# A change to a kernel

A Trainium2 kernel in raw Bass. Each change is traced through the code before it is run; then its result is given, and at the end why.

## The inputs

From the reference program:

~~~python
kernel_name = 'mk_adj_preln_d1_adj_768_d8fa71'
_drawn_inputs = setup_inputs
def setup_inputs(seed: int = 0):
    np.random.seed(seed)
    _w = jnp.asarray
    def _rec_inputs():
        import jax
        import jax.numpy as jnp
        _gk = jax.random.key(seed)
        x = -0.0004039 + 1 * jax.random.normal(jax.random.fold_in(_gk, 1), (128, 64, 768), jnp.float32)
        _w = (1.0 + jnp.arange(64, dtype=jnp.float32)) ** -0.5
        _w = _w / _w.mean()
        _pij = jnp.clip(0.125 * _w[:, None] * _w[None, :], 0.0, 1.0)
        _a = jax.random.uniform(jax.random.fold_in(_gk, 2), (128, 64, 64)) < _pij
        _af = _a.astype(jnp.float32)
        adj = _af
        return x, adj
    x, adj = _rec_inputs()
    def _L0_gnn_setup():
        import jax, jax.numpy as jnp
        import numpy as np
        B, S, H, L = (32, 512, 768, 2)
        def _layer_norm(z, a, b, eps=0.001):
            mu = jnp.mean(z, axis=-1, keepdims=True)
            sigma = jnp.std(z, axis=-1, keepdims=True, ddof=1)
            return (z - mu) / (sigma + eps) * a + b
        key = jax.random.key(seed)
        ks = jax.random.split(key, 6)
        hidden_state = jax.random.normal(ks[0], (B, S, H), dtype=jnp.float32)
        adjacency_matrix = (jax.random.uniform(ks[1], (B, S, S)) < 0.2).astype(jnp.float32)
        W_left = 0.05 * jax.random.normal(ks[2], (L, H, H), dtype=jnp.float32)
        W_right = 0.05 * jax.random.normal(ks[3], (L, H, H), dtype=jnp.float32)
        W_lin = 0.05 * jax.random.normal(ks[4], (L, H, H), dtype=jnp.float32)
        b_lin = jnp.zeros((L, H), dtype=jnp.float32)
        ln_a = jnp.ones((L, H), dtype=jnp.float32)
        ln_b = jnp.zeros((L, H), dtype=jnp.float32)
        return {'hidden_state': hidden_state, 'adjacency_matrix': adjacency_matrix, 'W_left': W_left, 'W_right': W_right, 'W_lin': W_lin, 'b_lin': b_lin, 'ln_a': ln_a, 'ln_b': ln_b}
    _L0_gnn_all = _L0_gnn_setup()
    _L0_gnn_in = {k: v for k, v in _L0_gnn_all.items() if k in ('W_left', 'W_right', 'W_lin', 'b_lin', 'ln_a', 'ln_b', )}
    del _L0_gnn_all
    return {
        "x": x,
        "adj": adj,
        "L0_gnn_W_left": _L0_gnn_in["W_left"],
        "L0_gnn_W_right": _L0_gnn_in["W_right"],
        "L0_gnn_W_lin": _L0_gnn_in["W_lin"],
        "L0_gnn_b_lin": _L0_gnn_in["b_lin"],
        "L0_gnn_ln_a": _L0_gnn_in["ln_a"],
        "L0_gnn_ln_b": _L0_gnn_in["ln_b"],
    }
def setup_inputs(seed=0):
    import zlib
    import numpy as np
    out = dict(_drawn_inputs(seed))
    spreads = {'L0_gnn_b_lin': (0.0, 0.1), 'L0_gnn_ln_a': (1.0, 0.2), 'L0_gnn_ln_b': (0.0, 0.1)}
    factors = {}
    for name, (base, spread) in spreads.items():
        noise = np.random.default_rng([zlib.crc32(name.encode()), seed]).standard_normal(out[name].shape)
        drawn = base * np.exp(spread * noise) if base else spread * noise
        out[name] = jnp.asarray(drawn.astype(out[name].dtype))
    for name, factor in factors.items():
        out[name] = (out[name] * factor).astype(out[name].dtype)
    return out
~~~

## The kernel

This version passes the check below. Parts that the changes do not touch are left out, as marked.

~~~python
from contextlib import ExitStack
import concourse.bass as bass
from concourse import mybir
P = 128
F32 = mybir.dt.float32
F16 = mybir.dt.float16
ALU = mybir.AluOpType
ACT = mybir.ActivationFunctionType
W_SCALE = 2.0 ** 6
ATT_SCALE = 2.0 ** 11
LN_X_EPS = 1e-5
LN_EPS = 1e-3
DEN_EPS = 1e-10
def wait(eng, sem, count):
    if isinstance(count, int) and count <= 0:
        return
    eng.wait_ge(sem, count)
def build(nc, x, adj, adjt, wt, b_lin, ln_a, ln_b, out):
    GRAPHS, S, _ = adj.shape
    H = x.shape[1]
    K = H // P
    HALF = H // 2
    PAIRS = 4
    ROWS = PAIRS * P
    GG = 2 * PAIRS
    NGROUP = GRAPHS // GG
    ITER = NGROUP // 2
    TEMPER_INV = 1.0 / float(H) ** 0.5
    STD_FIX = (H / (H - 1.0)) ** 0.5
    MB = 2 * K
    VH = 2 * PAIRS
    X_STEP = 7
    WCH = 6 * K
    WSLOT = 4
    with ExitStack() as ctx:
        def sb(name, shape, dt=F32):
            return ctx.enter_context(nc.sbuf_tensor(name, shape, dt))
        def sem(name):
            return ctx.enter_context(nc.semaphore(name))
        w_hi = [sb(f"w_hi{m}", [P, K, H], F16) for m in range(6)]
        w_lo = [sb(f"w_lo{m}", [P, K, H], F16) for m in range(6)]
        ht_hi = [sb(f"ht_hi{i}", [P, K, ROWS], F16) for i in range(2)]
        ht_lo = [sb(f"ht_lo{i}", [P, K, ROWS], F16) for i in range(2)]
# ... lines 44 to 49 left out
        norm_rows = [sb(f"norm_rows{i}", [P, H]) for i in range(2)]
        res_rows = [sb(f"res_rows{i}", [P, H]) for i in range(2)]
        x_in = [sb(f"x_in{i}", [P, H]) for i in range(2)]
        h_hi = [sb(f"h_hi{i}", [P, H], F16) for i in range(2)]
        h_lo = [sb(f"h_lo{i}", [P, H], F16) for i in range(2)]
# ... lines 55 to 70 left out
        x_var = sb("x_var", [P, PAIRS])
        x_scale = sb("x_scale", [P, PAIRS])
        x_bias = sb("x_bias", [P, PAIRS])
        c_bn = sb("c_bn", [P, PAIRS, 2, 6])
        c_mv = sb("c_mv", [P, PAIRS, 2])
        c_sd = sb("c_sd", [P, PAIRS])
        c_den = sb("c_den", [P, PAIRS])
        c_scale = sb("c_scale", [P, PAIRS])
        carrier = sb("carrier", [P, 1])
        c_bias = sb("c_bias", [P, PAIRS])
        w_stage = [t[:] for t in (res_rows[0], res_rows[1], norm_rows[0], norm_rows[1])]
        for t in (v_hi, v_lo):
            halves = t[:].rearrange("p a h -> p (a h)").bitcast(F32)
            w_stage += [halves[:, 0:H], halves[:, H:2 * H]]
        x_stage = []
        for t in (ht_hi[1], ht_lo[1]):
            halves = t[:].rearrange("p a h -> p (a h)").bitcast(F32)
            x_stage += [halves[:, 0:H], halves[:, H:2 * H]]
        ps_w = [ctx.enter_context(nc.psum_tensor(f"ps_w{i}", [P, 512], F32)) for i in range(4)]
        ps_s = ctx.enter_context(nc.psum_tensor("ps_s", [P, GG, S], F32))
        ps_s_flat = ps_s[:].rearrange("p g r -> p (g r)")
        ps_x = ctx.enter_context(nc.psum_tensor("ps_x", [P, 512], F32))
        ps_c = [ctx.enter_context(nc.psum_tensor(f"ps_c{i}", [P, 512], F32)) for i in range(2)]
# ... lines 94 to 110 left out
        s_x_bias = sem("x_bias_done")
        s_x_norm = sem("x_norm_done")
# ... lines 113 to 137 left out
        s_c_scale = sem("c_scale_done")
        s_c_bias = sem("c_bias_done")
        s_norm = sem("norm_done")
        s_na = sem("norm_times_a_done")
        s_nb = sem("norm_plus_b_done")
        s_h_hi = sem("h_hi_done")
        s_h_lo = sem("h_lo_done")
        s_final = sem("final_done")
        s_ht = [sem(f"ht_in{i}") for i in range(2)]
        s_carrier = sem("sync_carrier")
        def all_units(eng, unit):
            unit(0, 0)
            with eng.Fori(0, ITER - 1) as i:
                unit(1, i)
                unit(2, i)
                unit(3, i)
                unit(0, i + 1)
            unit(1, ITER - 1)
            unit(2, ITER - 1)
            unit(3, ITER - 1)
        def has_context(pos, it):
            return not (pos == 0 and isinstance(it, int) and it == 0)
        def transposes(pos):
            return pos in (1, 2)
        def finals(pos, it):
            return pos in (0, 3) and has_context(pos, it)
        def is_last(pos, it):
            return pos == 3 and isinstance(it, int) and it == ITER - 1
        def last_banks(p):
            return (ps_c[0], ps_c[1]) if p % 2 == 0 else (ps_s_flat, ps_x)
        def final_group(pos, it):
            return 2 * it if pos == 3 else 2 * it - 1
        def prepares(pos, it):
            return pos == 0 or (pos == 3 and not (isinstance(it, int) and it == ITER - 1))
        def prepared_group(pos, it):
            return 2 * it + 1 if pos == 0 else 2 * it + 2
        w_slot = [c % (2 * WSLOT) if c < 4 * WSLOT else c % WSLOT for c in range(WCH)]
        w_before = [max([b for b in range(c) if w_slot[b] == w_slot[c]], default=-1) for c in range(WCH)]
        w_turn = [1 if c < WSLOT else w_slot[WSLOT:c + 1].count(w_slot[c]) for c in range(WCH)]
        w_in = s_w_first + [s_w[w_slot[c]] for c in range(WSLOT, WCH)]
        def load_weights(eng, c):
            wait(eng, s_w_lo, w_before[c] + 1)
            m, k = c // K, c % K
            eng.dma_start(w_stage[w_slot[c]], wt[m, k * P:(k + 1) * P, :]).then_inc(w_in[c], 16)
        def first_unit_chunks(step):
            before = lambda i: 2 * K + i + min(max(i - 4, 0), 4)
            return list(range(before(step), before(step + 1))) if 0 <= step < MB + VH else []
        assert sum(len(first_unit_chunks(i)) for i in range(MB + VH)) == WCH - 2 * K
        FIRST_ORDER = [(0, 0), (1, 0)]
        for o in range(K - 2):
            FIRST_ORDER += [(o, 1), (o + 2, 0)]
        FIRST_ORDER += [(K - 2, 1), (K - 1, 1)]
        def m_block(first, j):
            if not first:
                return j // 2, j % 2, ps_w[j % 4], j + 1
            o, side = FIRST_ORDER[j]
            return o, side, (ps_w + ps_c)[o] if side == 0 else ps_w[o % 2], K * side + o + 1
        def m_read(first, o, side):
            return FIRST_ORDER.index((o, side)) + 1 if first else 2 * o + side + 1
        block = ctx.enter_context(nc.Block())
        @block.sync
        def _(sp):
            def load_x(g, n, q):
                wait(sp, s_h_lo, PAIRS * (n + 1) + max(q - 1, 0))
                sp.dma_start(x_in[q % 2][:], x[bass.ds(g * ROWS + q * P, P), :]).then_inc(s_x_in[q % 2], 16)
            def load_res(G, p):
                wait(sp, s_out[p % 2], 32 * G + 16 * (p // 2))
                sp.dma_start(res_rows[p % 2][:], x[bass.ds(G * ROWS + p * P, P), :]).then_inc(s_res_in[p % 2], 16)
            def store(G, p):
                wait(sp, s_final, PAIRS * G + p + 1)
                sp.dma_start(out[bass.ds(G * ROWS + p * P, P), :], res_rows[p % 2][:]).then_inc(s_out[p % 2], 16)
            def transpose(u, p):
                for src, dst in ((h_hi, ht_hi), (h_lo, ht_lo)):
                    sp.dma_start_transpose(dst[u % 2][:, :, p * P:(p + 1) * P], src[p % 2][:]
                                           ).then_inc(s_ht[p % 2], 16)
            def transpose_next(pos, it, p):
                n = 4 * it + pos
                sp.wait_ge(s_h_lo, PAIRS * (n + 1) + p + 1)
                sp.sem_inc(s_carrier, 1)
                if p == 0 and has_context(pos, it):
                    sp.wait_ge(s_v, VH * n)
                    sp.sem_inc(s_carrier, 1)
                transpose(pos + 1, p)
            def load_adj(pos, it):
                n = 4 * it + pos
                g = 2 * it + pos % 2
                wait(sp, s_um, n)
                sp.dma_start(mask[0:S, :, :], adjt[bass.ds(g * GG, GG), :, :].rearrange("g j i -> j g i")
                             ).then_inc(s_adj_in, 16)
                sp.dma_start(mask[S:P, :, :], adj[bass.ds(g * GG, GG), :, :].rearrange("g j i -> j g i")
                             ).then_inc(s_adj_in, 16)
                wait(sp, s_e, 2 * n)
                of_pair = adjt[bass.ds(g * GG, GG), :, :].rearrange("(p s) j i -> s j p i", s=2)
                for s in range(2):
                    sp.dma_start(adj_e[s * S:(s + 1) * S, :, :], of_pair[s]).then_inc(s_adje_in, 16)
            def unit(pos, it):
                load_adj(pos, it)
                fin, pre = finals(pos, it), prepares(pos, it)
                G, g = final_group(pos, it), prepared_group(pos, it)
                n = 4 * it + pos
                if transposes(pos):
                    for p in range(PAIRS):
                        transpose_next(pos, it, p)
                if pre:
                    load_x(g, n, 0)
                    load_x(g, n, 1)
                if fin:
                    if pos == 3:
                        wait(sp, s_w_lo, WCH)
                    load_res(G, 0)
                    load_res(G, 1)
                    store(G, 0)
                    load_res(G, 2)
                    store(G, 1)
                    load_res(G, 3)
                    store(G, 2)
                    store(G, 3)
                if pre:
                    for p in range(PAIRS):
                        transpose_next(pos, it, p)
                        if p + 2 < PAIRS:
                            load_x(g, n, p + 2)
            for q in range(PAIRS):
                sp.dma_start(x_stage[q], x[q * P:(q + 1) * P, :]).then_inc(s_x0_in[q], 16)
                if q % 2 == 1:
                    for c in range(q - 1, q + 1):
                        load_weights(sp, c)
            for p in range(PAIRS):
                sp.wait_ge(s_h_lo, p + 1)
                transpose(0, p)
            for l in range(2):
                sp.dma_start(b_lin_bc[l][:], b_lin[l:l + 1, :].broadcast_to([P, H])).then_inc(s_const, 16)
                sp.dma_start(a_bc[l][:], ln_a[l:l + 1, :].broadcast_to([P, H])).then_inc(s_const, 16)
                sp.dma_start(b_bc[l][:], ln_b[l:l + 1, :].broadcast_to([P, H])).then_inc(s_const, 16)
            all_units(sp, unit)
            G = NGROUP - 1
            load_res(G, 0)
            load_res(G, 1)
            for p in range(PAIRS):
# ... lines 277 to 279 left out
            for i in range(2):
                wait(sp, s_out[i], 32 * NGROUP)
        @block.gpsimd
        def _(pool):
            steps = [0]
            def finish(ins):
                steps[0] += 1
                ins.then_inc(s_setup, 1)
                pool.wait_ge(s_setup, steps[0])
            finish(nc.gpsimd.memset(half_pow[:], 0.5))
            finish(nc.gpsimd.memset(neg_half_pow[:], -0.5))
            finish(nc.gpsimd.memset(tri[:], 1.0))
            finish(nc.gpsimd.affine_select(out=tri[0:S, :], in_=tri[0:S, :], compare_op=ALU.is_ge, fill=0.0,
                                           base=0, pattern=[[-1, S]], channel_multiplier=1))
            finish(nc.gpsimd.affine_select(out=tri[S:P, :], in_=tri[S:P, :], compare_op=ALU.is_gt, fill=0.0,
                                           base=0, pattern=[[1, S]], channel_multiplier=-1))
            finish(nc.gpsimd.memset(block_ones[:], 0.0))
            finish(nc.gpsimd.memset(block_ones[0:S, 0:S], 1.0))
            finish(nc.gpsimd.memset(block_ones[S:P, S:P], 1.0))
            def x_stats(g, q):
                pool.wait_ge(s_x_var, PAIRS * g + q + 1)
                nc.gpsimd.tensor_tensor(x_scale[:, q:q + 1], x_var[:, q:q + 1], neg_half_pow[:], ALU.pow
                                        ).then_inc(s_x_scale, 1)
            def context_stats(c, p):
                pool.wait_ge(s_c_mv, c + 1)
                nc.gpsimd.tensor_tensor(c_sd[:, p:p + 1], c_mv[:, p, 1:2], half_pow[:], ALU.pow).then_inc(s_c_sd, 1)
            prepared = [None] * WCH
            for q in range(PAIRS):
                prepared[first_unit_chunks(X_STEP + 2 * q)[0] + WSLOT - 1] = q
            def unit(pos, it):
                n = 4 * it + pos
                pool.wait_ge(s_adj_in, 32 * n + 32)
                nc.gpsimd.tensor_tensor(mask[:], mask[:], tri[:].unsqueeze(1).broadcast_to([P, GG, S]),
                                        ALU.mult).then_inc(s_mask, 1)
                if not has_context(pos, it):
                    for c in range(2 * K, WCH):
                        load_weights(pool, c)
                        if prepared[c] is not None:
                            x_stats(prepared_group(pos, it), prepared[c])
                    return
                for p in range(PAIRS):
                    context_stats(4 * (n - 1) + p, p)
                if prepares(pos, it):
                    for q in range(PAIRS):
                        x_stats(prepared_group(pos, it), q)
            for q in range(PAIRS):
                x_stats(0, q)
            for c in range(WSLOT, 2 * K):
                load_weights(pool, c)
            all_units(pool, unit)
            for p in range(PAIRS):
                context_stats(4 * (4 * ITER - 1) + p, p)
        @block.scalar
        def _(act):
            def split_weights(c):
                m, k = c // K, c % K
                act.wait_ge(w_in[c], 16 * w_turn[c])
                nc.scalar.activation(w_hi[m][:, k, :], w_stage[w_slot[c]], ACT.Copy, scale=W_SCALE
                                     ).then_inc(s_w_hi, 1)
            def x_norm(g, q):
                rows = x_stage[q] if isinstance(g, int) and g == 0 else x_in[q % 2][:]
                act.wait_ge(s_x_bias, PAIRS * g + q + 1)
                nc.scalar.activation(rows, rows, ACT.Relu, scale=x_scale[:, q:q + 1], bias=x_bias[:, q:q + 1]
                                     ).then_inc(s_x_norm, 1)
                return rows
            def h_hi_part(rows, u, p):
                wait(act, s_ht[p % 2], 32 * (2 * u + p // 2))
                nc.scalar.activation(h_hi[p % 2][:], rows, ACT.Relu).then_inc(s_h_hi, 1)
            def x_hi(g, u, q):
                rows = x_norm(g, q)
                act.wait_ge(s_x_norm, PAIRS * g + q + 1)
                h_hi_part(rows, u, q)
            def norm(c, p, slot_wait, banks=ps_c):
                if p >= 2:
                    act.wait_ge(*slot_wait)
                act.wait_ge(s_c_bias, c + 1)
                for i in range(2):
                    ins = nc.scalar.activation(norm_rows[p % 2][:, i * HALF:(i + 1) * HALF], banks[i][:, 0:HALF],
                                               ACT.Identity, scale=c_scale[:, p:p + 1], bias=c_bias[:, p:p + 1])
                ins.then_inc(s_norm, 1)
            def last_norm(p):
                norm(4 * (4 * ITER - 1) + p, p, (s_final, PAIRS * (NGROUP - 1) + p - 1), last_banks(p))
            def prepare(pos, it, step):
                q = (step - X_STEP) // 2
                if prepares(pos, it) and 0 <= q < PAIRS and (step - X_STEP) % 2 == 1:
                    x_hi(prepared_group(pos, it), 4 * it + pos + 1, q)
            def unit(pos, it):
                n = 4 * it + pos
                first = isinstance(it, int) and n == 0
                for j in range(MB):
                    o, side, bank, ended = m_block(first, j)
                    act.wait_ge(s_m, MB * n + ended)
                    if side == 0:
                        wait(act, s_s, K * n + o - 1)
                    nc.scalar.activation(mt_hi[o % 2][:, :, side, :],
                                         bank[:].rearrange("f (g r) -> f g r", r=S), ACT.Copy,
                                         scale=1.0 / W_SCALE).then_inc(s_m_hi, 1)
                    if transposes(pos) and j in (3, 5, 7, 9):
                        p = (j - 3) // 2
                        act.wait_ge(s_nb, 4 * (n - 1) + p + 1)
                        h_hi_part(norm_rows[p % 2][:], n + 1, p)
                    if has_context(pos, it) and j in (2, 4, 6, 8):
                        if pos == 1:
                            act.wait_ge(s_w_lo, WCH)
                        p = j // 2 - 1
                        norm(4 * (n - 1) + p, p,
                             (s_final, PAIRS * final_group(pos, it) + p - 1) if finals(pos, it) else
                             (s_h_lo, PAIRS * (n + 1) + p - 1))
                    prepare(pos, it, j)
                    if first:
                        for c in first_unit_chunks(j):
                            split_weights(c)
                for h in range(VH):
                    act.wait_ge(s_v_sum, VH * n + h + 1)
                    if h == 0:
                        wait(act, s_av, 4 * n)
                    nc.scalar.activation(v_hi[:, h // 2, (h % 2) * HALF:(h % 2 + 1) * HALF], v_sum[h % 2][:],
                                         ACT.Copy).then_inc(s_v_hi, 1)
                    if h == 0:
                        act.wait_ge(s_um, n + 1)
                        nc.scalar.copy(u_shift[0:S, :, :], um[S:P, 0::2, :]).then_inc(s_shift, 1)
                        nc.scalar.copy(u_shift[S:P, :, :], um[0:S, 1::2, :]).then_inc(s_shift, 1)
                        act.wait_ge(s_u, 2 * n + 2)
                        nc.scalar.activation(e_t[:], u_shift[:], ACT.Exp, scale=TEMPER_INV).then_inc(s_exp, 1)
                    prepare(pos, it, MB + h)
                    if first:
                        for c in first_unit_chunks(MB + h):
                            split_weights(c)
                    if is_last(pos, it) and h == VH - 1:
                        last_norm(0)
            x_hi(0, 0, 0)
            split_weights(0)
            x_hi(0, 0, 1)
            split_weights(1)
            x_hi(0, 0, 2)
            split_weights(2)
            x_hi(0, 0, 3)
            split_weights(3)
            for c in range(4, 2 * K):
                split_weights(c)
            act.wait_ge(s_const, 6 * 16)
            all_units(act, unit)
            for p in range(1, PAIRS):
                last_norm(p)
        @block.vector
        def _(dve):
            def carry_wait():
                nc.vector.memset(carrier[:], 0.0)
            def split_weights(c):
                m, k = c // K, c % K
                dve.wait_ge(s_w_hi, c + 1)
                nc.vector.scalar_tensor_tensor(w_lo[m][:, k, :], w_stage[w_slot[c]], W_SCALE, w_hi[m][:, k, :],
                                               ALU.mult, ALU.subtract).then_inc(s_w_lo, 1)
            def x_row_stats(g, q):
                if isinstance(g, int) and g == 0:
                    rows = x_stage[q]
                    dve.wait_ge(s_x0_in[q], 16)
                else:
                    rows = x_in[q % 2][:]
                    dve.wait_ge(s_x_in[q % 2], 32 * g + 16 * (q // 2) - 16)
                for i in range(2):
                    nc.vector.bn_stats(x_bn[:, q, i, :], rows[:, i * HALF:(i + 1) * HALF]).then_inc(s_x_bn, 1)
                dve.wait_ge(s_x_bn, 8 * g + 2 * q + 2)
                carry_wait()
                nc.vector.bn_aggr(x_mv[:, q, :], x_bn[:, q, :, :].rearrange("p a b -> p (a b)")).then_inc(s_x_mv, 1)
                dve.wait_ge(s_x_mv, PAIRS * g + q + 1)
                nc.vector.tensor_scalar(x_var[:, q:q + 1], x_mv[:, q, 1:2], LN_X_EPS, None, ALU.add
                                        ).then_inc(s_x_var, 1)
            def x_shift(g, q):
                dve.wait_ge(s_x_scale, PAIRS * g + q + 1)
                nc.vector.scalar_tensor_tensor(x_bias[:, q:q + 1], x_mv[:, q, 0:1], -1.0, x_scale[:, q:q + 1],
                                               ALU.mult, ALU.mult).then_inc(s_x_bias, 1)
            def h_lo_part(rows, u, p):
                dve.wait_ge(s_h_hi, PAIRS * u + p + 1)
                nc.vector.scalar_tensor_tensor(h_lo[p % 2][:], rows, 0.0, h_hi[p % 2][:],
                                               ALU.max, ALU.subtract).then_inc(s_h_lo, 1)
            def context_stats(c, p, banks=ps_c):
                dve.wait_ge(s_av, c + 1)
                for i in range(2):
                    nc.vector.bn_stats(c_bn[:, p, i, :], banks[i][:, 0:HALF]).then_inc(s_c_bn, 1)
                dve.wait_ge(s_c_bn, 2 * c + 2)
                carry_wait()
                nc.vector.bn_aggr(c_mv[:, p, :], c_bn[:, p, :, :].rearrange("p a b -> p (a b)")).then_inc(s_c_mv, 1)
            def context_scale(c, p):
                dve.wait_ge(s_c_sd, c + 1)
                nc.vector.tensor_scalar(c_den[:, p:p + 1], c_sd[:, p:p + 1], STD_FIX, LN_EPS * ATT_SCALE,
                                        ALU.mult, ALU.add).then_inc(s_c_den, 1)
                dve.wait_ge(s_c_den, c + 1)
                nc.vector.reciprocal(c_scale[:, p:p + 1], c_den[:, p:p + 1]).then_inc(s_c_scale, 1)
                dve.wait_ge(s_c_scale, c + 1)
                nc.vector.scalar_tensor_tensor(c_bias[:, p:p + 1], c_mv[:, p, 0:1], -1.0, c_scale[:, p:p + 1],
                                               ALU.mult, ALU.mult).then_inc(s_c_bias, 1)
            def affine(c, p, layer):
                rows = norm_rows[p % 2]
                dve.wait_ge(s_norm, c + 1)
                nc.vector.tensor_tensor(rows[:], rows[:], a_bc[layer][:], ALU.mult).then_inc(s_na, 1)
                dve.wait_ge(s_na, c + 1)
                nc.vector.tensor_tensor(rows[:], rows[:], b_bc[layer][:], ALU.add).then_inc(s_nb, 1)
            def final(c, G, p):
                affine(c, p, 1)
                res = res_rows[p % 2]
                dve.wait_ge(s_nb, c + 1)
                dve.wait_ge(s_res_in[p % 2], 32 * G + 16 * (p // 2) + 16)
                nc.vector.scalar_tensor_tensor(res[:], norm_rows[p % 2][:], 0.0, res[:], ALU.max, ALU.add
                                               ).then_inc(s_final, 1)
            def v_lo_part(n, h):
                dve.wait_ge(s_v_hi, VH * n + h + 1)
                at = slice((h % 2) * HALF, (h % 2 + 1) * HALF)
                nc.vector.tensor_tensor(v_lo[:, h // 2, at], v_sum[h % 2][:], v_hi[:, h // 2, at], ALU.subtract
                                        ).then_inc(s_v_lo, 1)
            LAST = 4 * (4 * ITER - 1)
            def last_stats(p):
                context_stats(LAST + p, p, last_banks(p))
                context_scale(LAST + p, p)
            def prepare(pos, it, step):
                q, odd = divmod(step - X_STEP, 2)
                if prepares(pos, it):
                    if 1 <= q <= PAIRS and not odd:
                        h_lo_part(x_in[(q - 1) % 2][:], 4 * it + pos + 1, q - 1)
                    if 0 <= q < PAIRS:
                        (x_shift if odd else x_row_stats)(prepared_group(pos, it), q)
            def unit(pos, it):
                n = 4 * it + pos
                layer = pos // 2
                first = isinstance(it, int) and n == 0
                for j in range(MB):
                    o, side, bank, _ = m_block(first, j)
                    dve.wait_ge(s_m_hi, MB * n + j + 1)
                    nc.vector.scalar_tensor_tensor(mt_lo[o % 2][:, :, side, :],
                                                   bank[:].rearrange("f (g r) -> f g r", r=S),
                                                   1.0 / W_SCALE,
                                                   mt_hi[o % 2][:, :, side, :], ALU.mult, ALU.subtract
                                                   ).then_inc(s_m_lo, 1)
                    if has_context(pos, it) and j in (2, 4, 6, 8):
                        context_scale(4 * (n - 1) + j // 2 - 1, j // 2 - 1)
                    if has_context(pos, it) and j in (1, 3, 5, 7):
                        context_stats(4 * (n - 1) + j // 2, j // 2)
                    if transposes(pos) and j in (3, 5, 7, 9):
                        affine(4 * (n - 1) + (j - 3) // 2, (j - 3) // 2, 0)
                    if transposes(pos) and j in (4, 6, 8, 10):
                        p = (j - 4) // 2
                        h_lo_part(norm_rows[p % 2][:], n + 1, p)
                    if finals(pos, it) and j in (3, 5, 7, 9):
                        p = (j - 3) // 2
                        final(4 * (n - 1) + p, final_group(pos, it), p)
                    prepare(pos, it, j)
                    if first:
                        for c in first_unit_chunks(j - 1):
                            split_weights(c)
                for h in range(VH):
                    if h >= 1:
# ... lines 531 to 535 left out
                    if h == 0:
                        dve.wait_ge(s_s, K * n + K)
                        dve.wait_ge(s_mask, n + 1)
                        nc.vector.tensor_tensor(um[:], ps_s[:], mask[:], ALU.mult).then_inc(s_um, 1)
                        for s in range(2):
                            at = slice(s * S, (s + 1) * S)
# ... lines 542 to 544 left out
                    if h == 1:
                        dve.wait_ge(s_exp, n + 1)
                        dve.wait_ge(s_adje_in, 32 * n + 32)
                        nc.vector.tensor_tensor(e_t[:], e_t[:], adj_e[:], ALU.mult).then_inc(s_e, 2)
                    if h == 4:
                        dve.wait_ge(s_den, n + 1)
                        nc.vector.tensor_scalar(den[:], ps_x[:, 0:PAIRS * S].rearrange("p (a b) -> p a b", b=S),
                                                DEN_EPS, None, ALU.add).then_inc(s_den_rd, 1)
                        dve.wait_ge(s_den_rd, n + 1)
                        nc.vector.reciprocal(den[:], den[:]).then_inc(s_recip, 1)
                        dve.wait_ge(s_recip, n + 1)
                        nc.vector.scalar_tensor_tensor(e_t[:], e_t[:], ATT_SCALE, den[:], ALU.mult, ALU.mult
                                                       ).then_inc(s_att, 1)
                        dve.wait_ge(s_att, n + 1)
                        for s in range(2):
                            at = slice(s * S, (s + 1) * S)
                            nc.vector.tensor_copy(att_hi[at, :, at], e_t[at, :, :]).then_inc(s_att_hi, 1)
                        for s in range(2):
                            at = slice(s * S, (s + 1) * S)
                            dve.wait_ge(s_att_hi, 2 * n + 1 + s)
                            nc.vector.tensor_tensor(att_lo[at, :, at], e_t[at, :, :], att_hi[at, :, at],
                                                    ALU.subtract).then_inc(s_att_lo, 1)
                    prepare(pos, it, MB + h)
                    if first:
# ... lines 569 to 573 left out
                if first:
                    for c in first_unit_chunks(MB + VH - 1):
                        split_weights(c)
            nc.vector.memset(att_hi[:], 0.0).then_inc(s_clear, 1)
            nc.vector.memset(att_lo[:], 0.0).then_inc(s_clear, 1)
            dve.wait_ge(s_clear, 2)
            x_row_stats(0, 0)
            x_row_stats(0, 1)
            x_shift(0, 0)
            x_shift(0, 1)
            x_row_stats(0, 2)
            h_lo_part(x_stage[0], 0, 0)
            x_shift(0, 2)
            split_weights(0)
            x_row_stats(0, 3)
            h_lo_part(x_stage[1], 0, 1)
            x_shift(0, 3)
            split_weights(1)
            h_lo_part(x_stage[2], 0, 2)
            split_weights(2)
            h_lo_part(x_stage[3], 0, 3)
            split_weights(3)
            for c in range(4, 2 * K):
                split_weights(c)
            dve.wait_ge(s_const, 6 * 16)
            all_units(dve, unit)
            for p in range(1, PAIRS):
                last_stats(p)
                final(LAST + p - 1, NGROUP - 1, p - 1)
            final(LAST + PAIRS - 1, NGROUP - 1, PAIRS - 1)
        @block.tensor
        def _(pe):
            def three_passes(ps, pieces, sem, weights_moving=False):
                last = len(pieces) - 1
                for i, (st_hi, st_lo, mv_hi, mv_lo) in enumerate(pieces):
                    nc.tensor.matmul(ps, st_hi, mv_hi, start=(i == 0), stop=False)
                    nc.tensor.matmul(ps, st_hi, mv_lo, start=False, stop=False)
                    ins = nc.tensor.matmul(ps, st_lo, mv_hi, start=False, stop=(i == last))
                if sem is not None:
                    ins.then_inc(sem, 1)
            def scores(n, buf, o, first):
                pe.wait_ge(s_m_lo, MB * n + m_read(first, o, 1))
                if o == 0:
                    wait(pe, s_um, n)
                for q in range(GG):
                    at = slice(q * S, (q + 1) * S)
# ... lines 620 to 626 left out
            def context_of(p, banks):
                for i in range(2):
                    at = slice(i * HALF, (i + 1) * HALF)
                    three_passes(banks[i][:, 0:HALF],
                                 [(att_hi[:, p, :], att_lo[:, p, :], v_hi[:, p, at], v_lo[:, p, at])],
                                 s_av if i == 1 else None)
            def context(c, p, n):
                if p == 0:
                    pe.wait_ge(s_att_lo, 2 * n)
                    pe.wait_ge(s_v_lo, VH * n)
                wait(pe, s_norm, c)
                context_of(p, ps_c)
            def last_context(p):
                n = 4 * ITER - 1
                if p == 0:
                    pe.wait_ge(s_att_lo, 2 * n + 2)
                pe.wait_ge(s_v_lo, VH * n + 2 * (p + 1))
                pe.wait_ge(s_norm, PAIRS * n + max(p - 1, 0))
                context_of(p, last_banks(p))
            def unit(pos, it):
                n = 4 * it + pos
                buf = pos % 2
                layer = pos // 2
                first = isinstance(it, int) and n == 0
                hh, hl = ht_hi[buf], ht_lo[buf]
                if first:
                    for p in range(PAIRS):
                        pe.wait_ge(s_ht[p % 2], 32 * (p // 2 + 1))
                        at = slice(p * P, (p + 1) * P)
                        for k in range(K):
                            pe.wait_ge(s_w_lo, k + 1)
                            for o in range(K):
                                of = slice(o * P, (o + 1) * P)
                                bank = (ps_w + ps_c)[o][:, at]
                                nc.tensor.matmul(bank, w_hi[0][:, k, of], hh[:, k, at],
                                                 start=(p == 0 and k == 0), stop=False, skip_group_check=True)
                                nc.tensor.matmul(bank, w_hi[0][:, k, of], hl[:, k, at], start=False, stop=False,
                                                 skip_group_check=True)
                                ins = nc.tensor.matmul(bank, w_lo[0][:, k, of], hh[:, k, at], start=False,
                                                       stop=(k == K - 1), skip_group_check=True)
                                if p == PAIRS - 1 and k == K - 1:
                                    ins.then_inc(s_m, 1)
                    pe.wait_ge(s_w_lo, 2 * K)
                else:
                    for i in range(2):
                        pe.wait_ge(s_ht[i], 64 * (n + 1))
                    if layer == 1:
                        pe.wait_ge(s_w_lo, WCH)
                for j in range(MB):
                    o, side = j // 2, j % 2
                    m = 3 * layer + side
                    bank = ps_w[o % 2] if first else ps_w[j % 4]
                    if first:
                        if side == 0:
                            continue
                        pe.wait_ge(s_m_lo, m_read(True, o, 0) if o < 2 else m_read(True, o - 2, 1))
                    elif j < 4:
                        wait(pe, s_v_sum, VH * n - 3 + j)
                    else:
                        pe.wait_ge(s_m_lo, MB * n + j - 3)
                    three_passes(bank[:],
                                 [(w_hi[m][:, k, o * P:(o + 1) * P], w_lo[m][:, k, o * P:(o + 1) * P],
# ... lines 689 to 693 left out
                if first:
                    pe.wait_ge(s_w_lo, 3 * K)
                for h in range(VH):
                    if h < 4:
                        pe.wait_ge(s_m_lo, MB if first else MB * n + MB - 3 + h)
                    else:
                        pe.wait_ge(s_v_sum, VH * n + h - 3)
                    m = 3 * layer + 2
                    rows = slice(h // 2 * P, (h // 2 + 1) * P)
# ... lines 703 to 708 left out
                    if h == 3:
                        pe.wait_ge(s_e, 2 * n + 2)
                        wait(pe, s_den_rd, n)
                        nc.tensor.matmul(ps_x[:, 0:PAIRS * S], block_ones[:], e_t[:].rearrange("p a b -> p (a b)"),
                                         start=True, stop=True).then_inc(s_den, 1)
                    if is_last(pos, it) and h >= VH - 2:
                        last_context(h - 6)
            pe.wait_ge(s_setup, 8)
            pe.wait_ge(s_clear, 2)
            all_units(pe, unit)
            last_context(2)
            last_context(3)
def kernel(**inputs):
# ... lines 722 to 726 left out
    B, S, H = x.shape
    rows = np.ascontiguousarray(x.reshape(B * S, H))
# ... lines 729 to 740 left out
    aps = [nc.dram_tensor(n, a.shape, mybir.dt.from_np(a.dtype), kind="ExternalInput").ap() for n, a in arrays.items()]
    out = nc.dram_tensor("out", (B * S, H), F32, kind="ExternalOutput").ap()
# ... lines 743 to 746 left out
~~~

## The check

Each version is built for the chip and then run in the instruction-level simulator with its race detector on. The run must end, and the outputs must be finite and agree with the reference within bounds. A version can fail by a data race, a semaphore race, a deadlock, NaN or inf, wrong values, a read of memory that it has not written, or a refusal by the build. The simulator fills memory that was never written with NaN and refuses most reads of bytes that still belong to an earlier tile.

## Change 1, to the kernel above

~~~diff
--- before.py
+++ after.py
@@ -78,6 +78,10 @@
         c_scale = sb("c_scale", [P, PAIRS])
         carrier = sb("carrier", [P, 1])
         c_bias = sb("c_bias", [P, PAIRS])
+        first_h = [(h_hi[i][:], h_lo[i][:]) for i in range(2)]
+        for t in x_in:
+            halves = t[:].bitcast(F16)
+            first_h.append((halves[:, 0:H], halves[:, H:2 * H]))
         w_stage = [t[:] for t in (res_rows[0], res_rows[1], norm_rows[0], norm_rows[1])]
         for t in (v_hi, v_lo):
             halves = t[:].rearrange("p a h -> p (a h)").bitcast(F32)
@@ -198,7 +202,10 @@
         @block.sync
         def _(sp):
             def load_x(g, n, q):
-                wait(sp, s_h_lo, PAIRS * (n + 1) + max(q - 1, 0))
+                if isinstance(n, int) and n == 0 and q < 2:
+                    sp.wait_ge(s_ht[q], 64)
+                else:
+                    sp.wait_ge(s_h_lo, PAIRS * (n + 1) + max(q - 1, 0))
                 sp.dma_start(x_in[q % 2][:], x[bass.ds(g * ROWS + q * P, P), :]).then_inc(s_x_in[q % 2], 16)
             def load_res(G, p):
                 wait(sp, s_out[p % 2], 32 * G + 16 * (p // 2))
@@ -206,18 +213,16 @@
             def store(G, p):
                 wait(sp, s_final, PAIRS * G + p + 1)
                 sp.dma_start(out[bass.ds(G * ROWS + p * P, P), :], res_rows[p % 2][:]).then_inc(s_out[p % 2], 16)
-            def transpose(u, p):
-                for src, dst in ((h_hi, ht_hi), (h_lo, ht_lo)):
-                    sp.dma_start_transpose(dst[u % 2][:, :, p * P:(p + 1) * P], src[p % 2][:]
-                                           ).then_inc(s_ht[p % 2], 16)
-            def transpose_next(pos, it, p):
+            def transpose(pos, it, p):
                 n = 4 * it + pos
                 sp.wait_ge(s_h_lo, PAIRS * (n + 1) + p + 1)
                 sp.sem_inc(s_carrier, 1)
                 if p == 0 and has_context(pos, it):
                     sp.wait_ge(s_v, VH * n)
                     sp.sem_inc(s_carrier, 1)
-                transpose(pos + 1, p)
+                for src, dst in ((h_hi, ht_hi), (h_lo, ht_lo)):
+                    sp.dma_start_transpose(dst[(pos + 1) % 2][:, :, p * P:(p + 1) * P], src[p % 2][:]
+                                           ).then_inc(s_ht[p % 2], 16)
             def load_adj(pos, it):
                 n = 4 * it + pos
                 g = 2 * it + pos % 2
@@ -237,7 +242,7 @@
                 n = 4 * it + pos
                 if transposes(pos):
                     for p in range(PAIRS):
-                        transpose_next(pos, it, p)
+                        transpose(pos, it, p)
                 if pre:
                     load_x(g, n, 0)
                     load_x(g, n, 1)
@@ -254,17 +259,22 @@
                     store(G, 3)
                 if pre:
                     for p in range(PAIRS):
-                        transpose_next(pos, it, p)
+                        transpose(pos, it, p)
                         if p + 2 < PAIRS:
                             load_x(g, n, p + 2)
             for q in range(PAIRS):
                 sp.dma_start(x_stage[q], x[q * P:(q + 1) * P, :]).then_inc(s_x0_in[q], 16)
-                if q % 2 == 1:
-                    for c in range(q - 1, q + 1):
+                if q == 1:
+                    for c in range(2):
                         load_weights(sp, c)
             for p in range(PAIRS):
+                sp.wait_ge(s_h_hi, p + 1)
+                sp.dma_start_transpose(ht_hi[0][:, :, p * P:(p + 1) * P], first_h[p][0]).then_inc(s_ht[p % 2], 16)
+                if p == 0:
+                    for c in range(2, WSLOT):
+                        load_weights(sp, c)
                 sp.wait_ge(s_h_lo, p + 1)
-                transpose(0, p)
+                sp.dma_start_transpose(ht_lo[0][:, :, p * P:(p + 1) * P], first_h[p][1]).then_inc(s_ht[p % 2], 16)
             for l in range(2):
                 sp.dma_start(b_lin_bc[l][:], b_lin[l:l + 1, :].broadcast_to([P, H])).then_inc(s_const, 16)
                 sp.dma_start(a_bc[l][:], ln_a[l:l + 1, :].broadcast_to([P, H])).then_inc(s_const, 16)
@@ -324,7 +334,9 @@
                         x_stats(prepared_group(pos, it), q)
             for q in range(PAIRS):
                 x_stats(0, q)
-            for c in range(WSLOT, 2 * K):
+                if q >= 2:
+                    load_weights(pool, WSLOT + q - 2)
+            for c in range(WSLOT + 2, 2 * K):
                 load_weights(pool, c)
             all_units(pool, unit)
             for p in range(PAIRS):
@@ -336,19 +348,19 @@
                 act.wait_ge(w_in[c], 16 * w_turn[c])
                 nc.scalar.activation(w_hi[m][:, k, :], w_stage[w_slot[c]], ACT.Copy, scale=W_SCALE
                                      ).then_inc(s_w_hi, 1)
-            def x_norm(g, q):
-                rows = x_stage[q] if isinstance(g, int) and g == 0 else x_in[q % 2][:]
-                act.wait_ge(s_x_bias, PAIRS * g + q + 1)
-                nc.scalar.activation(rows, rows, ACT.Relu, scale=x_scale[:, q:q + 1], bias=x_bias[:, q:q + 1]
-                                     ).then_inc(s_x_norm, 1)
-                return rows
             def h_hi_part(rows, u, p):
                 wait(act, s_ht[p % 2], 32 * (2 * u + p // 2))
                 nc.scalar.activation(h_hi[p % 2][:], rows, ACT.Relu).then_inc(s_h_hi, 1)
-            def x_hi(g, u, q):
-                rows = x_norm(g, q)
-                act.wait_ge(s_x_norm, PAIRS * g + q + 1)
-                h_hi_part(rows, u, q)
+            def x_norm(g, u, q):
+                first = isinstance(g, int) and g == 0
+                rows, high = (x_stage[q], first_h[q][0]) if first else (x_in[q % 2][:], h_hi[q % 2][:])
+                scale, bias = x_scale[:, q:q + 1], x_bias[:, q:q + 1]
+                if not first:
+                    act.wait_ge(s_ht[q % 2], 32 * (2 * u + q // 2))
+                act.wait_ge(s_x_bias, PAIRS * g + q + 1)
+                nc.scalar.activation(high, rows, ACT.Relu, scale=scale, bias=bias).then_inc(s_h_hi, 1)
+                act.wait_ge(s_h_hi, PAIRS * u + q + 1)
+                nc.scalar.activation(rows, rows, ACT.Relu, scale=scale, bias=bias).then_inc(s_x_norm, 1)
             def norm(c, p, slot_wait, banks=ps_c):
                 if p >= 2:
                     act.wait_ge(*slot_wait)
@@ -362,7 +374,7 @@
             def prepare(pos, it, step):
                 q = (step - X_STEP) // 2
                 if prepares(pos, it) and 0 <= q < PAIRS and (step - X_STEP) % 2 == 1:
-                    x_hi(prepared_group(pos, it), 4 * it + pos + 1, q)
+                    x_norm(prepared_group(pos, it), 4 * it + pos + 1, q)
             def unit(pos, it):
                 n = 4 * it + pos
                 first = isinstance(it, int) and n == 0
@@ -407,13 +419,13 @@
                             split_weights(c)
                     if is_last(pos, it) and h == VH - 1:
                         last_norm(0)
-            x_hi(0, 0, 0)
+            x_norm(0, 0, 0)
+            x_norm(0, 0, 1)
             split_weights(0)
-            x_hi(0, 0, 1)
             split_weights(1)
-            x_hi(0, 0, 2)
+            x_norm(0, 0, 2)
             split_weights(2)
-            x_hi(0, 0, 3)
+            x_norm(0, 0, 3)
             split_weights(3)
             for c in range(4, 2 * K):
                 split_weights(c)
@@ -449,10 +461,15 @@
                 dve.wait_ge(s_x_scale, PAIRS * g + q + 1)
                 nc.vector.scalar_tensor_tensor(x_bias[:, q:q + 1], x_mv[:, q, 0:1], -1.0, x_scale[:, q:q + 1],
                                                ALU.mult, ALU.mult).then_inc(s_x_bias, 1)
-            def h_lo_part(rows, u, p):
+            def h_lo_part(u, p):
                 dve.wait_ge(s_h_hi, PAIRS * u + p + 1)
-                nc.vector.scalar_tensor_tensor(h_lo[p % 2][:], rows, 0.0, h_hi[p % 2][:],
+                nc.vector.scalar_tensor_tensor(h_lo[p % 2][:], norm_rows[p % 2][:], 0.0, h_hi[p % 2][:],
                                                ALU.max, ALU.subtract).then_inc(s_h_lo, 1)
+            def x_lo(g, q):
+                rows, (high, low) = ((x_stage[q], first_h[q]) if isinstance(g, int) and g == 0 else
+                                     (x_in[q % 2][:], (h_hi[q % 2][:], h_lo[q % 2][:])))
+                dve.wait_ge(s_x_norm, PAIRS * g + q + 1)
+                nc.vector.tensor_tensor(low, rows, high, ALU.subtract).then_inc(s_h_lo, 1)
             def context_stats(c, p, banks=ps_c):
                 dve.wait_ge(s_av, c + 1)
                 for i in range(2):
@@ -495,7 +512,7 @@
                 q, odd = divmod(step - X_STEP, 2)
                 if prepares(pos, it):
                     if 1 <= q <= PAIRS and not odd:
-                        h_lo_part(x_in[(q - 1) % 2][:], 4 * it + pos + 1, q - 1)
+                        x_lo(prepared_group(pos, it), q - 1)
                     if 0 <= q < PAIRS:
                         (x_shift if odd else x_row_stats)(prepared_group(pos, it), q)
             def unit(pos, it):
@@ -518,7 +535,7 @@
                         affine(4 * (n - 1) + (j - 3) // 2, (j - 3) // 2, 0)
                     if transposes(pos) and j in (4, 6, 8, 10):
                         p = (j - 4) // 2
-                        h_lo_part(norm_rows[p % 2][:], n + 1, p)
+                        h_lo_part(n + 1, p)
                     if finals(pos, it) and j in (3, 5, 7, 9):
                         p = (j - 3) // 2
                         final(4 * (n - 1) + p, final_group(pos, it), p)
@@ -581,17 +598,17 @@
             x_row_stats(0, 1)
             x_shift(0, 0)
             x_shift(0, 1)
+            x_lo(0, 0)
             x_row_stats(0, 2)
-            h_lo_part(x_stage[0], 0, 0)
+            x_lo(0, 1)
             x_shift(0, 2)
             split_weights(0)
             x_row_stats(0, 3)
-            h_lo_part(x_stage[1], 0, 1)
             x_shift(0, 3)
             split_weights(1)
-            h_lo_part(x_stage[2], 0, 2)
+            x_lo(0, 2)
             split_weights(2)
-            h_lo_part(x_stage[3], 0, 3)
+            x_lo(0, 3)
             split_weights(3)
             for c in range(4, 2 * K):
                 split_weights(c)
~~~

### Trace

Step 1. The diff in order.
- Setup: `first_h`, four (high, low) pairs: `h_hi[0]/h_lo[0]`, `h_hi[1]/h_lo[1]`, then the fp16 halves of `x_in[0]` and of `x_in[1]`.
- sync `load_x`: for n=0, q<2 the wait becomes `s_ht[q]` >= 64; the rest keep `s_h_lo`.
- sync `transpose`: the helper is merged with `transpose_next`; destination `(pos + 1) % 2`.
- sync start: chunks 2 and 3 load after the first high transpose; high transposes wait on `s_h_hi`, low ones on `s_h_lo`, with sources from `first_h`.
- gpsimd: chunks 4 and 5 are loaded inside the `x_stats` loop.
- scalar: `x_norm` writes high from raw rows, then normalizes rows in place; `x_hi` goes, and with it the `s_ht` wait for the first group. Start order changes.
- vector: `h_lo_part` is narrowed to `norm_rows`; new `x_lo` waits on `s_x_norm` and subtracts. Start order changes.

Step 2. Shapes and operands of `first_h`. `x_in` is [128, 768] F32, so 3072 bytes per partition; as F16 it is 1536 elements. The halves are 0:768 and 768:1536, the second at byte 1536, which is element-aligned and a multiple of 32. `x_lo` subtracts an fp16 operand from an fp32 one into fp16, all in SBUF, as `v_lo_part` does. No space is added. This closes.

Step 3. Do the x_in bytes have one owner at a time? For group 0, `x_norm(0, 0, 2)` writes `x_in[0]` low-address half, and `x_lo(0, 2)` writes the other half. Both are read by the p=2 transposes. The first load into `x_in[0]` is `load_x(1, 0, 0)`, which waits for `s_ht[0]` >= 64: p=0 gives 16+16, p=2 gives 16+16, total 64 exactly. All four must have landed, because no other transpose on that semaphore is issued before this point in sync's stream. q=1 is the same on `s_ht[1]`. The vector read of the high half precedes `s_h_lo`, which precedes the low transpose. For q=2, `s_h_lo` >= 5 means `x_lo(1, 0)` has finished with `x_in[0]`. Closed by the 64.

Step 4. New order inside `x_norm`. High is written from raw `rows`, `s_h_hi` is awaited at 4u+q+1, then `rows` is overwritten and `s_x_norm` raised. The count is right: u=0 gives 1..4; u=1 (from unit 0, g=1) gives 5..8; the transposing units use `h_hi_part` with the same 4u+p+1. `x_lo` waits for `s_x_norm` = 4g+q+1, and that increment follows the high write. The write of `h_lo` in later units needs the previous low transpose done: scalar's `s_ht[q % 2]` >= 32*(2u + q//2) comes before `s_x_norm`, so it carries over. At u=1, q=0: 64; q=2: 96. Is `x_scale` overwritten too early by group 1? Its statistics follow the load that follows `s_ht`, which follows `x_lo`, which follows both activations. No fault.

Step 5. Weight chunks. `w_slot` of 2, 3, 4, 5 is the chunk itself and `w_before` is -1, so `load_weights` waits on nothing. Slots 2 and 3 are `norm_rows`, 4 and 5 are halves of `v_hi`; none has an earlier user. Each has its own semaphore at its first turn. Nothing is wrong here.

Step 6. Can the start hang? Scalar: x_norm 0, x_norm 1, split 0, split 1, x_norm 2. Vector: stats 0, 1, shifts 0, 1, `x_lo` 0, stats 2, `x_lo` 1, shift 2, split 0. Split 0 on scalar needs only chunk 0, issued by sync at q==1 without waits. Chunks 2 and 3 need `s_h_hi` >= 1, met by the first scalar instruction, which needs `x_shift(0, 0)`, run before any split. x_norm 2 needs shift 2, issued before vector's split 0. No cycle.

Step 7. The removed wait. In the old start, `x_hi` called `h_hi_part(rows, 0, q)` with `wait(act, s_ht[p % 2], 32 * (2 * u + p // 2))`. For p=2 that was `s_ht[0]` >= 32: both p=0 transposes had fully landed before the p=2 high part was written, and hence before any p=2 transpose was issued. p=3 did the same on `s_ht[1]`. The new code has `if not first:` around that wait, since pairs 2 and 3 have their own buffers. The buffer hazard is gone; did the wait serve something else?

Step 8. Increments of `s_ht[0]` at the start: high 0 (+16), low 0 (+16), high 2 (+16), low 2 (+16). Tensor still waits, for p=0, with `pe.wait_ge(s_ht[p % 2], 32 * (p // 2 + 1))`, that is 32, and then reads `hh` and `hl` at columns 0:128. The reader intends high 0 + low 0. Is high 2 kept from being issued before low 0 lands? Sync's stream between them is: low 0; wait `s_h_hi` >= 2; high 1; wait `s_h_lo` >= 2; low 1; wait `s_h_hi` >= 3; high 2. `s_h_hi` = 3 comes from `x_norm(0, 0, 2)`, behind x_norm 0 and 1, split 0 and 1, and `s_x_bias`. The vector path behind `s_x_bias` has stats, `x_lo` and shifts. None of these waits on `s_ht`. So high 2 may be in flight along with low 0.

Step 9. Would the queue itself order them? The Trainium skill's page "DMA: Bandwidth & Descriptors" says completion is not FIFO per issuing engine, and that two DMAs in flight sharing one semaphore let a wait be met by the later one's early engine completions. Thus 32 can be made of high 0 and part or all of high 2, with low 0 unlanded. Tensor would then read `ht_lo[0]` columns 0:128 while the transfer still writes them. For p=1 the same holds on `s_ht[1]` with high 3. The p=2 and p=3 waits at 64 are totals and safe.

Step 10. Do other steady-state waits suffer likewise? In later units scalar still waits for 32*(2u+1) before pair 2, so pair 0 has landed first. `s_x_in` and `s_res_in` loads into one slot are serialized by `s_h_lo` and `s_out`. `s_const` is awaited only at its total of 96. The fault is confined to the start.

Step 11. Forecast. The buffers, counts, operands and start order hold; one ordering was lost with the dropped wait. The tensor wait `s_ht[0]` >= 32 can be met by different sets of increments, which is a semaphore race independent of actual timing. Its consequence, a possible unordered read of `ht_lo[0]`, is secondary. A semaphore race is expected to be reported first; the remaining doubt is whether transfers of one queue are taken as completing in order.

Verdict before the run: it fails with a semaphore race (chance of passing: 12 in 100).

### Result

The version failed with a semaphore race.

~~~text
SemaphoreRace: PE (I-3959) waits for semaphore $168 ht_in0 >= 32, which can be met by SP (I-59) (incremented it to 16), SP (I-63) (incremented it to 32) and also by SP (I-63) (incremented it to 32), SP (I-69) (incremented it to 48): on hardware the wait may pass after either.
~~~

## Why change 1 failed

Another version passed the same check. Against the failing version:

~~~diff
--- before.py
+++ after.py
@@ -148,6 +148,7 @@
         s_h_lo = sem("h_lo_done")
         s_final = sem("final_done")
         s_ht = [sem(f"ht_in{i}") for i in range(2)]
+        s_ht_first = [sem(f"ht_first_in{p}") for p in range(PAIRS)]
         s_carrier = sem("sync_carrier")
         def all_units(eng, unit):
             unit(0, 0)
@@ -203,7 +204,7 @@
         def _(sp):
             def load_x(g, n, q):
                 if isinstance(n, int) and n == 0 and q < 2:
-                    sp.wait_ge(s_ht[q], 64)
+                    sp.wait_ge(s_ht_first[q + 2], 32)
                 else:
                     sp.wait_ge(s_h_lo, PAIRS * (n + 1) + max(q - 1, 0))
                 sp.dma_start(x_in[q % 2][:], x[bass.ds(g * ROWS + q * P, P), :]).then_inc(s_x_in[q % 2], 16)
@@ -269,12 +270,12 @@
                         load_weights(sp, c)
             for p in range(PAIRS):
                 sp.wait_ge(s_h_hi, p + 1)
-                sp.dma_start_transpose(ht_hi[0][:, :, p * P:(p + 1) * P], first_h[p][0]).then_inc(s_ht[p % 2], 16)
+                sp.dma_start_transpose(ht_hi[0][:, :, p * P:(p + 1) * P], first_h[p][0]).then_inc(s_ht_first[p], 16)
                 if p == 0:
                     for c in range(2, WSLOT):
                         load_weights(sp, c)
                 sp.wait_ge(s_h_lo, p + 1)
-                sp.dma_start_transpose(ht_lo[0][:, :, p * P:(p + 1) * P], first_h[p][1]).then_inc(s_ht[p % 2], 16)
+                sp.dma_start_transpose(ht_lo[0][:, :, p * P:(p + 1) * P], first_h[p][1]).then_inc(s_ht_first[p], 16)
             for l in range(2):
                 sp.dma_start(b_lin_bc[l][:], b_lin[l:l + 1, :].broadcast_to([P, H])).then_inc(s_const, 16)
                 sp.dma_start(a_bc[l][:], ln_a[l:l + 1, :].broadcast_to([P, H])).then_inc(s_const, 16)
@@ -349,14 +350,14 @@
                 nc.scalar.activation(w_hi[m][:, k, :], w_stage[w_slot[c]], ACT.Copy, scale=W_SCALE
                                      ).then_inc(s_w_hi, 1)
             def h_hi_part(rows, u, p):
-                wait(act, s_ht[p % 2], 32 * (2 * u + p // 2))
+                act.wait_ge(s_ht[p % 2], 32 * (2 * (u - 1) + p // 2))
                 nc.scalar.activation(h_hi[p % 2][:], rows, ACT.Relu).then_inc(s_h_hi, 1)
             def x_norm(g, u, q):
                 first = isinstance(g, int) and g == 0
                 rows, high = (x_stage[q], first_h[q][0]) if first else (x_in[q % 2][:], h_hi[q % 2][:])
                 scale, bias = x_scale[:, q:q + 1], x_bias[:, q:q + 1]
                 if not first:
-                    act.wait_ge(s_ht[q % 2], 32 * (2 * u + q // 2))
+                    wait(act, s_ht[q % 2], 32 * (2 * (u - 1) + q // 2))
                 act.wait_ge(s_x_bias, PAIRS * g + q + 1)
                 nc.scalar.activation(high, rows, ACT.Relu, scale=scale, bias=bias).then_inc(s_h_hi, 1)
                 act.wait_ge(s_h_hi, PAIRS * u + q + 1)
@@ -668,7 +669,7 @@
                 hh, hl = ht_hi[buf], ht_lo[buf]
                 if first:
                     for p in range(PAIRS):
-                        pe.wait_ge(s_ht[p % 2], 32 * (p // 2 + 1))
+                        pe.wait_ge(s_ht_first[p], 32)
                         at = slice(p * P, (p + 1) * P)
                         for k in range(K):
                             pe.wait_ge(s_w_lo, k + 1)
@@ -686,7 +687,7 @@
                     pe.wait_ge(s_w_lo, 2 * K)
                 else:
                     for i in range(2):
-                        pe.wait_ge(s_ht[i], 64 * (n + 1))
+                        pe.wait_ge(s_ht[i], 64 * n)
                     if layer == 1:
                         pe.wait_ge(s_w_lo, WCH)
                 for j in range(MB):
~~~

The tensor engine waits `pe.wait_ge(s_ht[p % 2], 32 * (p // 2 + 1))`, which is 32 for p=0, meaning the high and low transposes of pair 0. Pair 2 increments the same `s_ht[0]`. In the message I-59, I-63 and I-69 are likely high 0, low 0 and high 2, from the values 16, 32 and 48.

Sync issues high 2 after `s_h_hi` >= 3. That count no longer depends on `s_ht`, because `x_norm` skips its wait for the first group (`if not first:`). In the original kernel `h_hi_part` protected the same wait: for u=0, p=2 it required `s_ht[0]` >= 32 before `s_h_hi` could rise to 3.

The rule stands in both the message and the Trainium skill's DMA page: with two DMAs in flight on one semaphore, a later one's increments can fill an earlier one's count.

The repair cures it. Each pair gets its own `s_ht_first[p]`, whose full total is 32, and the tensor engine waits for that total. `load_x` waits on `s_ht_first[q + 2]`; the later `s_ht` waits lose the first 64, as in `64 * n`.

A run on a chip could give wrong values: the page reports stale data on trn2 from such sharing, and here the tensor engine could read a half-landed `ht_hi[0]` or `ht_lo[0]`. That harm was not run for this kernel.

The trace in hindsight. The forecast was right. Steps 7 to 9 decided it: the removed wait, the issue order on sync, and the count of 32. The message names a different mix from step 9: I-63 with I-69, likely leaving out high 0, where step 9 left out low 0. Both come from the same sharing. Of step 9's "part or all of high 2", only the partial mix is settled: the page says an increment lands only after its engine's earlier writes. Pair 1 on `s_ht[1]` was not named by the message. Step 5 rests on the left-out declaration of `s_w_first`. The result settles the doubt left in step 11: one queue's transfers are not taken as completing in order.

To carry over. When a change gives DMA sources their own buffers and drops the wait that guarded reuse, check whether that wait also kept two DMAs on one semaphore from being in flight together while a reader waits for a count below their sum.
